# Moving the load of the constant bias rows of `q_aug` and `k_aug` from the GpSimd queue to the sync queue, by way of DRAM scratch

A Trainium2 kernel in raw Bass, reviewed for correctness before it was run.

## The reference

~~~python
import numpy as np
import jax
import jax.numpy as jnp
def _softmax(x, axis=-1):
    return jax.nn.softmax(x, axis=axis)
def _gelu(x):
    return jax.nn.gelu(x, approximate=True)
def _silu(x):
    return jax.nn.silu(x)
def _sigmoid(x):
    return jax.nn.sigmoid(x)
def _layernorm(x, axis=-1, eps=1e-05):
    m = jnp.mean(x, axis=axis, keepdims=True)
    v = jnp.var(x, axis=axis, keepdims=True)
    return (x - m) / jnp.sqrt(v + eps)
def _scatter_add(tgt, idx, src, axis=0):
    return tgt.at[idx].add(src)
def _segment_sum(src, seg, n):
    return jax.ops.segment_sum(src, seg, n)
kernel_name = 'mk_macaron_d1_jaxref_r4_e17090'
def setup_inputs(seed: int=0):
    np.random.seed(seed)
    _w = jnp.asarray
    def _L0_attn_setup():
        import jax, jax.numpy as jnp
        import numpy as np
        H = 16
        def _alibi_slopes(n):
            start = 2.0 ** (-2.0 ** (-(np.log2(n) - 3)))
            return np.array([start * start ** i for i in range(n)], dtype=np.float32)
        key = jax.random.key(seed)
        ks = jax.random.split(key, 6)
        B, L, C = (2, 512, 256)
        scale = 0.02
        return {'q': jax.random.normal(ks[0], (B, L, C), dtype=jnp.float32), 'Wq': jax.random.normal(ks[1], (C, C), dtype=jnp.float32) * scale, 'Wk': jax.random.normal(ks[2], (C, C), dtype=jnp.float32) * scale, 'Wv': jax.random.normal(ks[3], (C, C), dtype=jnp.float32) * scale, 'Wo': jax.random.normal(ks[4], (C, C), dtype=jnp.float32) * scale, 'bo': jax.random.normal(ks[5], (C,), dtype=jnp.float32) * scale}
    _L0_attn_in = _L0_attn_setup()
    def _L0_ffn_setup():
        import jax, jax.numpy as jnp
        import numpy as np
        DIM = 256
        HIDDEN = 768
        SCALE = 1.0 / 127.0
        def _dequant(w_int, dtype):
            return w_int.astype(dtype) * jnp.asarray(SCALE, dtype)
        key = jax.random.key(seed)
        k_x, k_g, k_u, k_d = jax.random.split(key, 4)
        x = jax.random.normal(k_x, (4, 512, DIM), dtype=jnp.float32)
        w_gate = jax.random.randint(k_g, (HIDDEN, DIM), -127, 128, dtype=jnp.int32)
        w_up = jax.random.randint(k_u, (HIDDEN, DIM), -127, 128, dtype=jnp.int32)
        w_down = jax.random.randint(k_d, (DIM, HIDDEN), -127, 128, dtype=jnp.int32)
        return {'x': x, 'w_gate': w_gate, 'w_up': w_up, 'w_down': w_down}
    _L0_ffn_in = _L0_ffn_setup()
    _d = {'L0_attn_q': _L0_attn_in['q'], 'L0_attn_Wq': _L0_attn_in['Wq'], 'L0_attn_Wk': _L0_attn_in['Wk'], 'L0_attn_Wv': _L0_attn_in['Wv'], 'L0_attn_Wo': _L0_attn_in['Wo'], 'L0_attn_bo': _L0_attn_in['bo'], 'L0_ffn_w_gate': _L0_ffn_in['w_gate'], 'L0_ffn_w_up': _L0_ffn_in['w_up'], 'L0_ffn_w_down': _L0_ffn_in['w_down']}
    _x0 = _d['L0_attn_q']
    _d['L0_attn_q'] = jax.random.normal(jax.random.fold_in(jax.random.key(seed), 1), (8, 512, 256), dtype=_x0.dtype)
    del _x0
    return _d
def reference(L0_attn_q, L0_attn_Wq, L0_attn_Wk, L0_attn_Wv, L0_attn_Wo, L0_attn_bo, L0_ffn_w_gate, L0_ffn_w_up, L0_ffn_w_down):
    def _L0_attn_ref(q, Wq, Wk, Wv, Wo, bo):
        import jax, jax.numpy as jnp
        import numpy as np
        H = 16
        def _alibi_slopes(n):
            start = 2.0 ** (-2.0 ** (-(np.log2(n) - 3)))
            return np.array([start * start ** i for i in range(n)], dtype=np.float32)
        B, L, C = q.shape
        D = C // H
        inv_sqrt_d = jnp.asarray(D, q.dtype) ** (-0.5)
        def proj(x, W):
            return (x @ W.T).reshape(B, L, H, D).transpose(0, 2, 1, 3)
        qh, kh, vh = (proj(q, Wq), proj(q, Wk), proj(q, Wv))
        pos = jnp.arange(L)
        rel = jnp.abs(pos[None, :] - pos[:, None]).astype(q.dtype)
        slopes = jnp.asarray(_alibi_slopes(H), dtype=q.dtype)
        bias = (-slopes)[:, None, None] * rel
        scores = jnp.einsum('bhld,bhsd->bhls', qh, kh) * inv_sqrt_d + bias[None]
        attn = jax.nn.softmax(scores, axis=-1)
        out = jnp.einsum('bhls,bhsd->bhld', attn, vh)
        out = out.transpose(0, 2, 1, 3).reshape(B, L, C)
        return out @ Wo.T + bo
    def _L0_ffn_ref(x, w_gate, w_up, w_down):
        import jax, jax.numpy as jnp
        import numpy as np
        DIM = 256
        HIDDEN = 768
        SCALE = 1.0 / 127.0
        def _dequant(w_int, dtype):
            return w_int.astype(dtype) * jnp.asarray(SCALE, dtype)
        wg = _dequant(w_gate, x.dtype)
        wu = _dequant(w_up, x.dtype)
        wd = _dequant(w_down, x.dtype)
        gate = jnp.einsum('bsd,hd->bsh', x, wg)
        up = jnp.einsum('bsd,hd->bsh', x, wu)
        h = jax.nn.silu(gate) * up
        return jnp.einsum('bsh,dh->bsd', h, wd)
    x = L0_attn_q
    x = x + 0.5 * _L0_ffn_ref(_layernorm(x, axis=-1), L0_ffn_w_gate, L0_ffn_w_up, L0_ffn_w_down)
    x = x + _L0_attn_ref(_layernorm(x, axis=-1), L0_attn_Wq, L0_attn_Wk, L0_attn_Wv, L0_attn_Wo, L0_attn_bo)
    x = x + 0.5 * _L0_ffn_ref(_layernorm(x, axis=-1), L0_ffn_w_gate, L0_ffn_w_up, L0_ffn_w_down)
    return x
_drawn_inputs = setup_inputs
def setup_inputs(seed=0):
    import zlib
    import numpy as np
    out = dict(_drawn_inputs(seed))
    spreads = {}
    factors = {'L0_attn_Wq': 35.652,
     'L0_attn_Wk': 35.332,
     'L0_attn_Wv': 34.73,
     'L0_attn_Wo': 34.803,
     'L0_attn_bo': 64.0}
    for name, (base, spread) in spreads.items():
        noise = np.random.default_rng([zlib.crc32(name.encode()), seed]).standard_normal(out[name].shape)
        drawn = base * np.exp(spread * noise) if base else spread * noise
        out[name] = jnp.asarray(drawn.astype(out[name].dtype))
    for name, factor in factors.items():
        out[name] = (out[name] * factor).astype(out[name].dtype)
    return out
~~~

## The kernel before

This version passed the check below.

Parts that the change does not touch are left out, as marked.

~~~python
from contextlib import ExitStack
import numpy as np
import concourse.bass as bass
from concourse import mybir
F32 = mybir.dt.float32
F32R = mybir.dt.float32r
I32 = mybir.dt.int32
ALU = mybir.AluOpType
ACT = mybir.ActivationFunctionType
P = 128
B, L, C = 8, 512, 256
H, D = 16, 16
FF = 768
TT = L // P
KC = C // P
FT = FF // P
QH = 4
NQ = H // QH
STEPS = 2 * TT
SEG = 64
NSEG = L // SEG
ROW_BIAS = 4 * D
ROW_MAX = ROW_BIAS + 4 * NSEG
ROWS = ROW_MAX + 2
PUTS = 16 * 4
DEQ = float(np.float32(1.0 / 127.0))
EXACT = 4096.0
EPS = 1e-5
MAGIC = float(0x5F3759DF)
NEWTON = 3
LINKS = 3 + 3 * NEWTON
LN_OPS = TT + TT + LINKS
# ... lines 33 to 40 left out
def tables():
    s = slopes()
    pos = np.arange(L, dtype=np.float64)
    centre = SEG * np.arange(NSEG) + (SEG - 1) / 2
    inside = (np.arange(L)[None, :] // SEG) == np.arange(NSEG)[:, None]
    one = inside.astype(np.float32)
    off = np.where(inside, pos[None, :] - centre[:, None], 0.0).astype(np.float32)
    qb = np.zeros((4 * NSEG, H, L), np.float32)
    for h in range(H):
        a_hi, a_lo = hi_lo(one * s[h])
# ... lines 51 to 61 left out
FILLS = {
# ... lines 63 to 69 left out
ALL_FILLS = list(FILLS.values())
BANKS_BEFORE = {"qk0_next": 0, "qk1_next": 1, "qk2_next": 2, "qk3_next": 3, "v0_next": 4, "v1_next": 5, "max0_next": 7}
FILLS_BEFORE = list(BANKS_BEFORE)
FIRST_FILLS = [f for f in ALL_FILLS if not f.endswith("_prev")]
LAST_FILLS = [f for f in ALL_FILLS if not f.endswith("_next") or f.startswith("xt")]
TAIL_FILLS = ["heads3_prev", "turn1_prev", "out0_prev", "out1_prev"]
TAIL_AT = {0: "heads3_prev", 2: "turn1_prev", 4: "out0_prev", 5: "out1_prev"}
WEIGHT_SCORES, WEIGHT_VALUES = 2, 4.4
LN_SHARE = 0.8
WEIGHTS = {"heads": 2, "max": 2, "turn": 2, "xt": 2, "qk": 6, "v": 6, "out": 6}
MAX_TILES = 2 * NQ * STEPS
MAX_LEAD = 28
def pieces(n, s):
    if s % 2 == 0:
        return ("scores", "half0", "half1")
    if (n, s - 1) in FILLS:
        return ("scores", "values", "half0", "half1")
    return ("scores", "half0", "half1", "values")
def spread_tiles():
    def weight(n, s, piece):
        share = LN_SHARE if n == 0 and s < 5 else 1
        if piece.startswith("half"):
            return WEIGHTS[FILLS[n, s].split("_")[0][:-1]] / 2 * share if (n, s) in FILLS else 0
        return (WEIGHT_SCORES if piece == "scores" else WEIGHT_VALUES) * share
    steps = [(n, s) for n in range(NQ) for s in range(STEPS)]
    whole = sum(weight(n, s, piece) for n, s in steps for piece in pieces(n, s))
    done, made, out = 0.0, 0, {}
    for n, s in steps:
        out[n, s] = []
        for piece in pieces(n, s):
            done += weight(n, s, piece)
            until = int(MAX_TILES * done / whole + 1e-6)
            out[n, s].append(until - made)
            made = until
    assert made == MAX_TILES
    return out
TILES_AT = spread_tiles()
SPLIT_POOL, SPLIT_DVE, HEADS, OUT = ("qk", "turn"), ("xt",), ("heads",), ("out",)
SPLIT = SPLIT_POOL + SPLIT_DVE
STAGED = SPLIT + HEADS + OUT
def count_before(b, name, kinds):
    def of(fills):
        return len([f for f in fills if f.startswith(kinds)])
    def at(fills):
        return of(fills[:fills.index(name)])
    if isinstance(b, int):
        if b < 0:
            return at(FILLS_BEFORE)
        if b == 0:
            return of(FILLS_BEFORE) + at(FIRST_FILLS)
        if b >= B - 1:
            until = of(FILLS_BEFORE) + of(FIRST_FILLS) + (B - 2) * of(ALL_FILLS)
            return until + (at(LAST_FILLS) if b == B - 1 else of(LAST_FILLS) + at(TAIL_FILLS))
    return b * of(ALL_FILLS) + (of(FILLS_BEFORE) + of(FIRST_FILLS) - of(ALL_FILLS) + at(ALL_FILLS))
def fill_no(b, name):
    return count_before(b, name, ("",))
def slot_of(b, name):
    assert len([f for f in ALL_FILLS if f.startswith(STAGED)]) % 2 == 0
    return count_before(b if isinstance(b, int) else 1, name, STAGED) % 2
def two_before(b, name):
    def of(fills):
        return [f for f in fills if f.startswith(STAGED)]
    if isinstance(b, int) and b < 0:
        fills, earlier = of(FILLS_BEFORE), []
    elif isinstance(b, int) and b == 0:
        fills, earlier = of(FIRST_FILLS), of(FILLS_BEFORE)
    elif isinstance(b, int) and b == B - 1:
        fills, earlier = of(LAST_FILLS), of(ALL_FILLS)
    elif isinstance(b, int) and b >= B:
        fills, earlier = TAIL_FILLS, of(LAST_FILLS)
    else:
        fills, earlier = of(ALL_FILLS), of(ALL_FILLS)
        assert of(FIRST_FILLS)[-2:] == earlier[-2:]
    i = fills.index(name)
    if i >= 2:
        return b, fills[i - 2]
    return (b - 1, earlier[i - 2]) if earlier else None
def build_program(nc, d_x, d_wgu, d_wdn, d_watt, d_bo, d_qb, d_kb, d_diag, d_eye, d_out):
    d_parts = nc.dram_tensor("parts_scratch", (NQ, 2, QH * D, 4, L), F32).ap()
    with ExitStack() as ctx:
        def sem(name):
            return ctx.enter_context(nc.semaphore(name))
        cursor = [-(-nc.sbuf_base // 32) * 32]
        def sb(name, shape, dt=F32, at=None):
            size = 4 * int(np.prod(shape[1:]))
            offset = cursor[0] if at is None else at
            if at is None:
                cursor[0] += -(-size // 32) * 32
            assert offset + size <= nc.sbuf_usable_end
            return nc.alloc_sbuf_tensor_at(name, shape, dt, offset=offset)
        def here():
            return cursor[0]
        x_sb = sb("x_sb", [P, B * TT * C])
        wgu_r = sb("wgu_r", [P, KC, 2 * FF], F32R, at=here())
        wgu = sb("wgu", [P, KC, 2 * FF])
        wdn_r = sb("wdn_r", [P, FT, C], F32R, at=here())
        wdn = sb("wdn", [P, FT, C])
        wqkv = sb("wqkv", [P, 2, KC, 3 * C], F32R)
        wo = sb("wo", [P, 2, KC, C], F32R)
        bo = sb("bo", [P, C])
        eye = sb("eye", [P, P])
        diag = sb("diag", [P, H, P])
        q_aug = sb("q_aug", [P, H, L], F32R)
        wgu_i = sb("wgu_i", [P, KC, 2 * FF], I32, at=here())
        wdn_i = sb("wdn_i", [P, FT, C], I32, at=here() + 4 * KC * 2 * FF)
        k_aug = sb("k_aug", [P, H, L], F32R)
        v_aug = sb("v_aug", [P, TT, H, 2 * D])
        xn = sb("xn", [P, TT, C])
        xnt = sb("xnt", [P, 2, KC, L], F32R)
        row_max = sb("row_max", [P, 2, TT, QH])
        max_in = sb("max_in", [P, TT, 2 * QH])
        den = sb("den", [P, 2, TT, QH, 1])
        stats = sb("stats", [P, 2, TT, 6])
        mean_var = sb("mean_var", [P, 2, TT, 2])
        var = sb("var", [P, 2, TT])
        rstd = sb("rstd", [P, 2, TT])
        newton = sb("newton", [P, 2, TT])
        kept_mean = sb("kept_mean", [P, B * TT])
        kept_rstd = sb("kept_rstd", [P, B * TT])
        w_max = sb("w_max", [P, KC + 2])
        w_top = sb("w_top", [P, 1])
        beyond = sb("beyond", [P, 1], I32)
        own = here()
        hid = sb("hid", [P, 2, L])
        hid_r = sb("hid_r", [P, 2, FT, L], F32R)
        gated = sb("gated", [P, 2, L])
        ffn_end = here()
        w_att = sb("w_att", [P, KC, 4 * C])
        cursor[0] = own
        probs = sb("probs", [P, 2, QH, L])
        parts1 = sb("parts1", [P, 2, 2, L], F32R)
        v_new = sb("v_new", [P, TT, C])
        max_row = sb("max_row", [2 * QH, L], F32R)
        assert here() <= ffn_end
        cursor[0] = ffn_end
        parts = [sb("parts0", [P, 2, 2, L], F32R), parts1]
        heads_t = sb("heads_t", [P, L])
        heads = sb("heads", [P, TT, C])
        att_t = sb("att_t", [P, 2, KC, L], F32R)
        stage = sb("stage", [P, 2, L])
        ps = ctx.enter_context(nc.psum_tensor("ps", [P, 8, L], F32))
        scores_at, max_at, pv, misc = 0, 4, ps[:, 6, :], 7
        gate_at, up_at, turn_at, y_at = 0, 2, 4, 6
        def first(b):
            return isinstance(b, int) and b == 0
        def max_bank(b, tile):
            if first(b) and tile < 2 * STEPS:
                return ps[:, (4, 5, 2, 3)[tile % 4], :], 4
            return ps[:, max_at + tile % 2, :], 2
        def bank_of(b, name):
            return ps[:, BANKS_BEFORE[name] if isinstance(b, int) and b < 0 else misc, :]
        x_in = [sem(f"x_loaded{b}") for b in range(B)]
        gu_in = [sem(f"gu_in{k}") for k in range(KC)]
        dn_in, eye_in, watt_in, att_in, aug_in, stored = (
            sem(n) for n in ("dn_in", "eye_in", "watt_in", "att_in", "aug_in", "stored"))
        w_ready, w_seen, w_reduced, beyond_ready = (sem(n) for n in ("w_ready", "w_seen", "w_reduced", "beyond_ready"))
        watt_hi, watt_ready, w_general = sem("watt_hi"), sem("watt_ready"), sem("w_general")
        ln_step, xn_ready, kept = sem("ln_step"), sem("xn_ready"), sem("kept")
        ffn = [{n: sem(f"{n}_{w}") for n in ("turned", "xnt_ready", "gate_done", "up_done", "gated_ready",
                                             "hid_ready", "hid_hi", "hid_lo", "xnt_hi", "y_done", "y_used")} for w in ("a", "c")]
        ones_set, bo_added = sem("ones_set"), sem("bo_added")
        filled, drained = sem("filled"), sem("drained")
        split_hi = sem("split_hi")
        done = {kinds: sem(f"{kinds[0]}_done") for kinds in (SPLIT_POOL, SPLIT_DVE, HEADS, OUT)}
        def wait_done(eng, b, name):
            kinds = next(k for k in done if name.startswith(k))
            eng.wait_ge(done[kinds], count_before(b, name, kinds) + 1)
        s1_done, s1_used = sem("s1_done"), sem("s1_used")
        neg_hi, neg_ready = sem("neg_hi"), sem("neg_ready")
        aug_done = [sem(f"aug_done{n}") for n in range(NQ)]
        parts_out = sem("parts_out")
        max_moved = sem("max_moved")
        st_done, exp_done, fixed = sem("st_done"), sem("exp_done"), sem("fixed")
        pv_done, heads_t_ready, den_ready, v_ready = (sem(n) for n in ("pv_done", "heads_t_ready", "den_ready", "v_ready"))
        block = ctx.enter_context(nc.Block())
        def wait(eng, s, value):
            if not (isinstance(value, int) and value <= 0):
                eng.wait_ge(s, value)
        def turns(eng, body):
            body(0)
            with eng.Fori(1, B - 1) as b:
                body(b)
            body(B - 1)
        def last(b):
            return isinstance(b, int) and b == B - 1
        def fills_of(b):
            return FIRST_FILLS if first(b) else LAST_FILLS if last(b) else ALL_FILLS
        def x_of(b, tile, n=1):
            at = b * (TT * C) + tile * C
            return x_sb[:, bass.ds(at, n * C)]
        def fill_parts(b, name):
            base = name.split("_")[0]
            seq = b + 1 if name.endswith("_next") else b - 1 if name.endswith("_prev") else b
            return seq, base[:-1], int(base[-1])
        def hi_and_lo(name):
            base = name.split("_")[0]
            kind, part = base[:-1], int(base[-1])
            if kind == "qk":
                return parts[part // 2][:, part % 2, 0, :], parts[part // 2][:, part % 2, 1, :]
            to = xnt if kind == "xt" else att_t
            return to[:, 0, part, :], to[:, 1, part, :]
        @block.sync
        def _(sp):
            sp.dma_start(x_sb[:, 0:TT * C], d_x[0]).then_inc(x_in[0], 16)
            for k in range(KC):
                sp.dma_start(wgu_i[:, k, :], d_wgu[k * P:(k + 1) * P, :]).then_inc(gu_in[k], 16)
            sp.dma_start(eye[:], d_eye).then_inc(eye_in, 16)
            sp.dma_start(wdn_i[:], d_wdn.rearrange("(k p) n -> p k n", p=P)).then_inc(dn_in, 16)
            for b in range(1, B):
                sp.dma_start(x_sb[:, b * TT * C:(b + 1) * TT * C], d_x[b]).then_inc(x_in[b], 16)
                if b == 1:
                    sp.dma_start(w_att[:], d_watt.rearrange("(k p) n -> p k n", p=P)).then_inc(watt_in, 16)
            sp.dma_start(bo[:], d_bo.to_broadcast([P, C])).then_inc(att_in, 16)
            sp.dma_start(diag[:], d_diag).then_inc(att_in, 16)
            def put_parts(quad, of=(0, 1)):
                these = slice((quad % 2) * QH * D, (quad % 2 + 1) * QH * D)
                for is_k in of:
                    for twice in range(2):
                        rows = slice(twice, 4, 2) if is_k else slice(2 * twice, 2 * twice + 2)
                        sp.dma_start(d_parts[quad, is_k, :, rows, :], parts[quad // 2][these, is_k, :, :].bitcast(F32)
                                     ).then_inc(parts_out, 16)
            def get_rows(quad, count):
                sp.wait_ge(parts_out, PUTS * count)
                for is_k, aug in ((0, q_aug), (1, k_aug)):
                    sp.dma_start(aug[0:ROW_BIAS, quad * QH:(quad + 1) * QH, :].bitcast(F32),
                                 d_parts[quad, is_k].rearrange("(h d) r t -> (d r) h t", h=QH)
                                 ).then_inc(aug_done[quad], 16)
            for quad in range(NQ):
                for is_k in range(2):
                    wait_done(sp, -1, f"qk{2 * (quad // 2) + is_k}_next")
                    put_parts(quad, (is_k,))
                get_rows(quad, quad + 1)
            def turn(b):
                for n in range(NQ):
                    if not last(b):
                        if n == 0:
                            wait_done(sp, b, "qk1_next")
                            put_parts(0)
                        elif n == 1:
                            put_parts(1)
                        elif n == 2:
                            wait_done(sp, b, "qk3_next")
                            put_parts(2)
                            put_parts(3)
                        sp.wait_ge(st_done, b * (NQ * STEPS) + (n + 1) * STEPS)
                        get_rows(n, NQ * (b + 1) + (n + 1 if n < 2 else NQ))
            turns(sp, turn)
            def store(b):
                sp.wait_ge(ffn[1]["y_used"], 2 * b + 2)
                sp.dma_start(d_out[b], x_of(b, 0, TT)).then_inc(stored, 16)
            for b in range(B):
                store(b)
            sp.wait_ge(stored, 16 * B)
        @block.gpsimd
        def _(pool):
            pool.wait_ge(w_seen, KC + 2)
            nc.gpsimd.partition_all_reduce(w_top[:, :], w_max[:, KC + 1:KC + 2], P, bass.bass_isa.ReduceOp.max).then_inc(w_reduced, 1)
            def lay_rows():
                pool.wait_ge(w_ready, KC + 1)
                pool.wait_ge(watt_ready, 1)
                for h in range(0, H, H // 2):
                    pool.dma_start(q_aug[ROW_BIAS:ROW_MAX, h:h + H // 2, :], d_qb[:, h:h + H // 2, :]).then_inc(aug_in, 16)
                    pool.dma_start(k_aug[ROW_BIAS:ROWS, h:h + H // 2, :],
                                   d_kb.rearrange("r (o t) -> r o t", o=1).to_broadcast([ROWS - ROW_BIAS, H // 2, L])
                                   ).then_inc(aug_in, 16)
                nc.gpsimd.memset(v_aug[:], 1.0).then_inc(ones_set, 1)
                pool.wait_ge(ones_set, 1)
            def split_hidden(w, b):
                s = ffn[w]
                for f in range(FT):
                    if w == 1 and first(b) and f - 1 in TAIL_AT:
                        take(B, TAIL_AT[f - 1])
                    pool.wait_ge(s["hid_hi"], FT * b + f + 1)
                    nc.gpsimd.tensor_tensor(hid_r[:, 1, f, :], hid[:, f % 2, :], hid_r[:, 0, f, :].bitcast(F32),
                                            ALU.subtract).then_inc(s["hid_lo"], 1)
                if w == 1 and first(b):
                    take(B, TAIL_AT[FT - 1])
                if w == 0 and first(b):
                    lay_rows()
            turns(pool, lambda b: split_hidden(0, b))
            def place_v(b, quad):
                nc.gpsimd.tensor_copy(
                    v_aug[:, :, quad * QH:(quad + 1) * QH, 0:D],
                    v_new[:, :, quad * QH * D:(quad + 1) * QH * D].rearrange("p t (g d) -> p t g d", g=QH),
                ).then_inc(v_ready, 1)
            def split(b, name):
                hi, lo = hi_and_lo(name)
                pool.wait_ge(split_hi, count_before(b, name, SPLIT) + 1)
                nc.gpsimd.tensor_tensor(lo, stage[:, slot_of(b, name), :], hi.bitcast(F32), ALU.subtract
                                        ).then_inc(done[SPLIT_POOL], 1)
            def add_out(b, name):
                seq, kind, part = fill_parts(b, name)
                pool.wait_ge(bo_added, TT * (seq + 1))
                pool.wait_ge(drained, fill_no(b, name) + 1)
                xs = x_of(seq, 2 * part, 2)
                nc.gpsimd.tensor_tensor(xs, stage[:, slot_of(b, name), :], xs, ALU.add).then_inc(done[OUT], 1)
            def take(b, name):
                if name.startswith(SPLIT_POOL):
                    split(b, name)
                elif name.startswith("out"):
                    add_out(b, name)
            for name in FILLS_BEFORE:
                take(-1, name)
            pool.wait_ge(drained, fill_no(-1, "v1_next") + 1)
            for quad in range(3):
                place_v(0, quad)
            pool.wait_ge(att_in, 16 * 2)
            def add_bo(b):
                pool.wait_ge(xn_ready, TT * (B + b) + TT)
                for tile in range(TT):
                    nc.gpsimd.tensor_tensor(x_of(b, tile), x_of(b, tile), bo[:], ALU.add).then_inc(bo_added, 1)
            add_bo(0)
            def turn(b):
                for n in range(NQ):
                    for s in range(STEPS):
                        kt, pair = s // 2, s % 2
                        g = b * (NQ * STEPS) + n * STEPS + s
                        if (n, s) == (0, 3) and not first(b):
                            pool.wait_ge(pv_done, b * (NQ * TT))
                        if (n, s) == (3, 0) and not last(b):
                            pool.wait_ge(pv_done, b * (NQ * TT) + 2 * TT)
                            pool.wait_ge(drained, fill_no(b, "v1_next") + 1)
                        if (n, s) == (3, 4) and not last(b):
                            pool.wait_ge(pv_done, b * (NQ * TT) + 3 * TT)
                        pool.wait_ge(exp_done, g + 1)
                        tile = probs[:, kt % 2, 2 * pair:2 * pair + 2, kt * P:(kt + 1) * P]
                        nc.gpsimd.tensor_tensor(tile, tile, diag[:, n * QH + 2 * pair:n * QH + 2 * pair + 2, :],
                                                ALU.mult).then_inc(fixed, 1)
                        if (n, s) == (0, 3):
                            place_v(b, 3)
                        if not last(b):
                            if (n, s) == (1, 0):
                                add_bo(b + 1)
                            if (n, s) == (3, 0):
                                place_v(b + 1, 0)
                                place_v(b + 1, 1)
                            if (n, s) == (3, 4):
                                place_v(b + 1, 2)
                        name = FILLS.get((n, s))
                        if name in fills_of(b):
                            take(b, name)
            turns(pool, turn)
            turns(pool, lambda b: split_hidden(1, b))
        @block.scalar
        def _(act):
            def ffn_turn(w, b):
# ... lines 416 to 435 left out
            def turned(w, b):
                s = ffn[w]
                for k in range(KC):
                    if w == 0 and isinstance(b, int) and b == B:
                        act.wait_ge(s["up_done"], FT * B)
                    act.wait_ge(s["turned"], 2 * b + k + 1 - 2 * w)
                    nc.scalar.copy(xnt[:, 0, k, :], ps[:, turn_at + k, :]).then_inc(s["xnt_hi"], 1)
            for k in range(KC):
                act.wait_ge(gu_in[k], 16)
                nc.scalar.copy(wgu_r[:, k, :], wgu_i[:, k, :]).then_inc(w_ready, 1)
            act.wait_ge(dn_in, 16)
            nc.scalar.copy(wdn_r[:], wdn_i[:]).then_inc(w_ready, 1)
            turned(0, 0)
            act.wait_ge(watt_in, 16)
# ... lines 450 to 452 left out
            def drain(b, name):
# ... lines 454 to 474 left out
                elif kind == "max":
# ... lines 476 to 479 left out
                    for i in range(2):
                        act.dma_start(q_aug[ROW_MAX + i:ROW_MAX + i + 1, part * QH:(part + 1) * QH, :].bitcast(F32),
                                      max_row[i * QH:(i + 1) * QH, :].bitcast(F32)).then_inc(max_moved, 16)
            for name in FILLS_BEFORE:
# ... lines 484 to 507 left out
        def _(dve):
# ... lines 509 to 549 left out
            def turned(w, b):
                s = ffn[w]
                for k in range(KC):
                    dve.wait_ge(s["xnt_hi"], 2 * b + k + 1 - 2 * w)
                    nc.vector.tensor_tensor(xnt[:, 1, k, :], ps[:, turn_at + k, :], xnt[:, 0, k, :].bitcast(F32),
# ... lines 555 to 615 left out
            def split_weights():
                dve.wait_ge(watt_hi, 2)
                nc.vector.tensor_tensor(wqkv[:, 1, :, :], w_att[:, :, 0:3 * C], wqkv[:, 0, :, :].bitcast(F32),
                                        ALU.subtract).then_inc(watt_ready, 1)
                nc.vector.tensor_tensor(wo[:, 1, :, :], w_att[:, :, 3 * C:4 * C], wo[:, 0, :, :].bitcast(F32),
                                        ALU.subtract).then_inc(watt_ready, 1)
            dve.wait_ge(x_in[0], 16)
            for tile in range(TT):
# ... lines 624 to 633 left out
            ln_apply(2 * TT, 0, range(TT))
            for k in range(1, KC):
                dve.wait_ge(gu_in[k], 16)
                largest(k, wgu_i[:, k, :])
            dve.wait_ge(dn_in, 16)
            largest(KC, wdn_i[:].rearrange("p k n -> p (k n)"))
            dve.wait_ge(w_seen, KC + 1)
            largest(KC + 1, w_max[:, 0:KC + 1])
            turned(0, 0)
            dve.wait_ge(w_reduced, 1)
            nc.vector.tensor_scalar(beyond[:, :], w_top[:, :], EXACT, None, ALU.is_gt).then_inc(beyond_ready, 1)
            dve.wait_ge(beyond_ready, 1)
            with dve.If(dve.value_load(beyond[0:1, 0:1], min_val=0, max_val=1) != 0):
                dve.wait_ge(w_ready, KC + 1)
                nc.vector.tensor_copy(wgu[:], wgu_i[:]).then_inc(w_general, 1)
                nc.vector.tensor_copy(wdn[:], wdn_i[:]).then_inc(w_general, 1)
# ... lines 650 to 681 left out
            def divide(b, name):
# ... lines 683 to 687 left out
                nc.vector.tensor_tensor(
                    heads[:, :, part * QH * D:(part + 1) * QH * D].rearrange("p t (g d) -> p t g d", g=QH),
                    got[:, :, :, 0:D], den[:, part % 2, :, :, :].to_broadcast([P, TT, QH, D]), ALU.mult
                ).then_inc(done[HEADS], 1)
            row_maxima(0, -MAX_LEAD, 0)
# ... lines 693 to 737 left out
        def _(pe):
            def matmul(out, lhs, rhs, start, stop, **k):
                return nc.tensor.matmul(out, lhs, rhs, start=start, stop=stop, **k)
            def turn_x(w, b):
# ... lines 742 to 745 left out
                else:
                    wait(pe, s["xnt_ready"], 2 * b)
                for k in range(KC):
                    for t in range(TT):
                        ins = nc.tensor.transpose(ps[:, turn_at + k, t * P:(t + 1) * P],
                                                  xn[:, t, k * P:(k + 1) * P], eye[:])
                    ins.then_inc(s["turned"], 1)
            def split_products(out, lhs, lhs_at, rhs, rhs_at, halves=range(KC)):
                for k in halves:
                    for a, c in ((0, 0), (0, 1), (1, 0)):
                        ins = matmul(out, lhs[:, a, k, lhs_at], rhs[:, c, k, rhs_at], (k, a, c) == (0, 0, 0),
                                     (k, a, c) == (KC - 1, 1, 0))
                return ins
            def fill(b, name, halves=(0, 1)):
# ... lines 760 to 820 left out
            def gate_up(weights, dtype, s, b):
                for f in range(FT):
                    wait(pe, s["hid_ready"], FT * b + f - 1)
                    for which, at, done in ((0, gate_at, "gate_done"), (1, up_at, "up_done")):
                        w0 = which * FF + f * P
                        for k in range(KC):
                            for part in range(2):
                                moving = xnt[:, part, k, :]
                                ins = matmul(ps[:, at + f % 2, :], weights[:, k, w0:w0 + P],
                                             moving if dtype == F32R else moving.bitcast(F32),
                                             k == 0 and part == 0, k == KC - 1 and part == 1)
                        ins.then_inc(s[done], 1)
                    if s is ffn[1] and first(b) and f in TAIL_AT:
                        fill(B, TAIL_AT[f])
                    if s is ffn[0] and last(b) and f == FT - 2:
                        turn_x(0, b + 1)
            def down(weights, dtype, w, b):
                s = ffn[w]
                for f in range(FT):
                    if f == 3 and not last(b):
                        turn_x(w, b + 1)
                    if f == 2 and last(b) and w == 0:
                        pe.wait_ge(s["xnt_ready"], 2 * (B + 1))
                        pe.wait_ge(s["hid_ready"], FT * B)
                        pe.wait_ge(watt_ready, 2)
                        fill(-1, "qk0_next")
                        fill(-1, "qk1_next")
                    for part in range(2):
                        pe.wait_ge(s["hid_lo" if part else "hid_hi"], FT * b + f + 1)
                        for t in range(TT):
                            out = ps[:, y_at + t // 2, (t % 2) * C:(t % 2 + 1) * C]
                            tokens = hid_r[:, part, f, t * P:(t + 1) * P]
                            ins = matmul(out, tokens if dtype == F32R else tokens.bitcast(F32), weights[:, f, :],
                                         f == 0 and part == 0 and t % 2 == 0, f == FT - 1 and part == 1,
                                         skip_group_check=True)
                            if f == FT - 1 and part == 1 and t % 2 == 1:
                                ins.then_inc(s["y_done"], 1)
            pe.wait_ge(eye_in, 16)
            turn_x(0, 0)
            pe.wait_ge(w_ready, KC + 1)
            pe.wait_ge(beyond_ready, 1)
            general = pe.value_load(beyond[0:1, 0:1], min_val=0, max_val=1)
            turns(pe, lambda b: ffn_turn(0, b))
            def scores_for_max(b, start, stop):
                for k in range(start, stop):
                    tile = k + MAX_LEAD
                    if last(b) and tile >= MAX_TILES:
                        return
                    quad, u = (tile // (2 * STEPS)) % NQ, tile % (2 * STEPS)
                    seq = b + tile // MAX_TILES
                    h, t = quad * QH + u // TT, u % TT
                    if u == 0:
                        pe.wait_ge(aug_done[quad], (seq + 1) * (16 * 2))
                    bank, back = max_bank(b, tile)
                    wait(pe, s1_used, b * MAX_TILES + tile + 1 - back)
                    matmul(bank, q_aug[0:ROW_MAX, h, t * P:(t + 1) * P], k_aug[0:ROW_MAX, h, :],
                           True, True).then_inc(s1_done, 1)
            def weigh_values(quad_no, quad, kt, seq):
                pe.wait_ge(fixed, quad_no * STEPS + 2 * kt + 2)
                if kt == 0:
                    pe.wait_ge(v_ready, seq * NQ + quad + 1)
                    wait(pe, heads_t_ready, quad_no)
                for g in range(QH):
                    ins = matmul(pv[32 * g:32 * g + 32, :], v_aug[:, kt, quad * QH + g, :], probs[:, kt % 2, g, :],
                                 kt == 0, kt == TT - 1, skip_group_check=True)
                ins.then_inc(pv_done, 1)
            for name in FILLS_BEFORE[2:-1]:
                fill(-1, name)
            pe.wait_ge(aug_in, 16 * 4)
            pe.wait_ge(drained, fill_no(-1, FILLS_BEFORE[-1]))
            pe.wait_ge(ffn[0]["y_used"], 2 * B)
            scores_for_max(0, -MAX_LEAD, 2 * STEPS - MAX_LEAD)
            fill(-1, FILLS_BEFORE[-1])
            scores_for_max(0, 2 * STEPS - MAX_LEAD, 0)
            def turn(b):
                made = 0
                for n in range(NQ):
                    for s in range(STEPS):
                        kt, pair = s // 2, s % 2
                        quad_no = b * NQ + n
                        g = quad_no * STEPS + s
                        if s == 0:
                            pe.wait_ge(max_moved, (quad_no + 1) * (16 * 2))
                        wait(pe, exp_done, g - 1)
                        for i in range(2):
                            h = n * QH + 2 * pair + i
                            ins = matmul(ps[:, scores_at + 2 * pair + i, :], k_aug[0:ROWS, h, kt * P:(kt + 1) * P],
                                         q_aug[0:ROWS, h, :], True, True)
                        ins.then_inc(st_done, 1)
                        name = FILLS.get((n, s))
                        for piece, count in zip(pieces(n, s), TILES_AT[n, s]):
                            if piece == "values" and s > 1:
                                weigh_values(quad_no, n, (s - 3) // 2, b)
                            elif piece == "values" and not (first(b) and n == 0):
                                weigh_values(quad_no - 1, (n - 1) % NQ, TT - 1, b)
                            elif piece.startswith("half") and name in fills_of(b):
                                fill(b, name, (int(piece[-1]),))
                            scores_for_max(b, made, made + count)
                            made += count
            turns(pe, turn)
            weigh_values(B * NQ - 1, NQ - 1, TT - 1, B - 1)
            pe.wait_ge(exp_done, B * NQ * STEPS)
            turns(pe, lambda b: ffn_turn(1, b))
def kernel(**inputs):
    import concourse.bacc as bacc
    from concourse.bass_utils import run_bass_kernel_spmd
    def laid(a):
        return np.ascontiguousarray(a)
    x = np.asarray(inputs["L0_attn_q"])
    arrays = {
        "x_in": laid(x.reshape(B, TT, P, C).transpose(0, 2, 1, 3)).reshape(B, P, TT * C),
        "w_gate_up": laid(np.concatenate([np.asarray(inputs["L0_ffn_w_gate"]).T,
                                          np.asarray(inputs["L0_ffn_w_up"]).T], axis=1)),
        "w_down": laid(np.asarray(inputs["L0_ffn_w_down"]).T),
        "w_att": laid(np.concatenate([np.asarray(inputs[f"L0_attn_W{n}"]).T for n in "qkvo"], axis=1)),
        "b_out": laid(np.asarray(inputs["L0_attn_bo"]).reshape(1, C)),
        **tables(),
    }
    nc = bacc.Bacc("TRN2", target_bir_lowering=False, num_devices=1, dynamic_dma_scratch_size=4096)
    args = [nc.dram_tensor(n, a.shape, mybir.dt.from_np(a.dtype), kind="ExternalInput").ap() for n, a in arrays.items()]
    args.append(nc.dram_tensor("x_out", (B, P, TT * C), F32, kind="ExternalOutput").ap())
    build_program(nc, *args)
    out = run_bass_kernel_spmd(nc, [arrays], core_ids=[0]).results[0]["x_out"]
    return laid(out.reshape(B, P, TT, C).transpose(0, 2, 1, 3)).reshape(B, L, C)
~~~

## The change

The constant ALiBi rows of `q_aug` and `k_aug` were laid by four casting DMAs that GpSimd issued after its first round of hidden splits. This version copies the tables into two DRAM scratch tensors, then has the sync engine write each set of rows with one plain DMA through a float32 view, as the projected rows already are. GpSimd keeps only the memset of ones in `v_aug`. The rows land early, under the first feed-forward, and GpSimd no longer spends time generating their descriptors.

~~~diff
--- before.py
+++ after.py
@@ -145,8 +145,10 @@
         return b, fills[i - 2]
     return (b - 1, earlier[i - 2]) if earlier else None
 def build_program(nc, d_x, d_wgu, d_wdn, d_watt, d_bo, d_qb, d_kb, d_diag, d_eye, d_out):
     d_parts = nc.dram_tensor("parts_scratch", (NQ, 2, QH * D, 4, L), F32).ap()
+    d_qrows = nc.dram_tensor("q_rows_scratch", (4 * NSEG, H, L), F32).ap()
+    d_krows = nc.dram_tensor("k_rows_scratch", (ROWS - ROW_BIAS, L), F32).ap()
     with ExitStack() as ctx:
         def sem(name):
             return ctx.enter_context(nc.semaphore(name))
         cursor = [-(-nc.sbuf_base // 32) * 32]
@@ -221,8 +223,9 @@
         x_in = [sem(f"x_loaded{b}") for b in range(B)]
         gu_in = [sem(f"gu_in{k}") for k in range(KC)]
         dn_in, eye_in, watt_in, att_in, aug_in, stored = (
             sem(n) for n in ("dn_in", "eye_in", "watt_in", "att_in", "aug_in", "stored"))
+        rows_in = sem("rows_in")
         w_ready, w_seen, w_reduced, beyond_ready = (sem(n) for n in ("w_ready", "w_seen", "w_reduced", "beyond_ready"))
         watt_hi, watt_ready, w_general = sem("watt_hi"), sem("watt_ready"), sem("w_general")
         ln_step, xn_ready, kept = sem("ln_step"), sem("xn_ready"), sem("kept")
         ffn = [{n: sem(f"{n}_{w}") for n in ("turned", "xnt_ready", "gate_done", "up_done", "gated_ready",
@@ -278,10 +281,18 @@
             for b in range(1, B):
                 sp.dma_start(x_sb[:, b * TT * C:(b + 1) * TT * C], d_x[b]).then_inc(x_in[b], 16)
                 if b == 1:
                     sp.dma_start(w_att[:], d_watt.rearrange("(k p) n -> p k n", p=P)).then_inc(watt_in, 16)
+            sp.dma_start(d_qrows, d_qb).then_inc(rows_in, 16)
+            sp.dma_start(d_krows, d_kb).then_inc(rows_in, 16)
             sp.dma_start(bo[:], d_bo.to_broadcast([P, C])).then_inc(att_in, 16)
             sp.dma_start(diag[:], d_diag).then_inc(att_in, 16)
+            sp.wait_ge(w_ready, KC + 1)
+            sp.wait_ge(rows_in, 16 * 2)
+            sp.dma_start(q_aug[ROW_BIAS:ROW_MAX, :, :].bitcast(F32), d_qrows).then_inc(aug_in, 16)
+            sp.dma_start(k_aug[ROW_BIAS:ROWS, :, :].bitcast(F32),
+                         d_krows.rearrange("r (o t) -> r o t", o=1).to_broadcast([ROWS - ROW_BIAS, H, L])
+                         ).then_inc(aug_in, 16)
             def put_parts(quad, of=(0, 1)):
                 these = slice((quad % 2) * QH * D, (quad % 2 + 1) * QH * D)
                 for is_k in of:
                     for twice in range(2):
@@ -323,16 +334,10 @@
         @block.gpsimd
         def _(pool):
             pool.wait_ge(w_seen, KC + 2)
             nc.gpsimd.partition_all_reduce(w_top[:, :], w_max[:, KC + 1:KC + 2], P, bass.bass_isa.ReduceOp.max).then_inc(w_reduced, 1)
-            def lay_rows():
+            def lay_ones():
                 pool.wait_ge(w_ready, KC + 1)
-                pool.wait_ge(watt_ready, 1)
-                for h in range(0, H, H // 2):
-                    pool.dma_start(q_aug[ROW_BIAS:ROW_MAX, h:h + H // 2, :], d_qb[:, h:h + H // 2, :]).then_inc(aug_in, 16)
-                    pool.dma_start(k_aug[ROW_BIAS:ROWS, h:h + H // 2, :],
-                                   d_kb.rearrange("r (o t) -> r o t", o=1).to_broadcast([ROWS - ROW_BIAS, H // 2, L])
-                                   ).then_inc(aug_in, 16)
                 nc.gpsimd.memset(v_aug[:], 1.0).then_inc(ones_set, 1)
                 pool.wait_ge(ones_set, 1)
             def split_hidden(w, b):
                 s = ffn[w]
@@ -344,9 +349,9 @@
                                             ALU.subtract).then_inc(s["hid_lo"], 1)
                 if w == 1 and first(b):
                     take(B, TAIL_AT[FT - 1])
                 if w == 0 and first(b):
-                    lay_rows()
+                    lay_ones()
             turns(pool, lambda b: split_hidden(0, b))
             def place_v(b, quad):
                 nc.gpsimd.tensor_copy(
                     v_aug[:, :, quad * QH:(quad + 1) * QH, 0:D],
@@ -885,9 +890,9 @@
                                  kt == 0, kt == TT - 1, skip_group_check=True)
                 ins.then_inc(pv_done, 1)
             for name in FILLS_BEFORE[2:-1]:
                 fill(-1, name)
-            pe.wait_ge(aug_in, 16 * 4)
+            pe.wait_ge(aug_in, 16 * 2)
             pe.wait_ge(drained, fill_no(-1, FILLS_BEFORE[-1]))
             pe.wait_ge(ffn[0]["y_used"], 2 * B)
             scores_for_max(0, -MAX_LEAD, 2 * STEPS - MAX_LEAD)
             fill(-1, FILLS_BEFORE[-1])
~~~

## The check

The check is the build for the chip, then a run in the instruction-level simulator with its race detector on. The run must end, and the outputs must be finite and agree with the reference within bounds. The ways it can end:

A. it passes
B. a data race: two accesses to the same memory (SBUF, PSUM or DRAM) that nothing orders, a PSUM bank conflict among them
C. a semaphore race: a wait that different increments can meet, or an increment or clear that is not ordered with a wait and can change what the wait sees
D. deadlock or hang: instructions wait on each other for ever, whether the build finds the cycle, the simulator stops, or the run times out
E. NaN or inf turns up in an output or on the way
F. wrong values: finite, but they differ from the reference by more than the check allows
G. a read of memory that was never written or still holds another tile's data, or an access out of bounds
H. the build refuses the kernel: no space, an operand or instruction that the hardware rules do not allow, or a check of the builder such as low-precision accumulation
I. the chip stops the program with an error

## The review, before the run

**Aliasing of the target.** `wgu_i` is placed with `at=here()` directly after `q_aug`, and `wdn_i` follows it. Neither moves the cursor, so `k_aug` starts at the same address. The integers take 4·2·1536 = 12 KiB plus 4·6·256 = 6 KiB per partition. `k_aug` takes 32 KiB, so all 18 KiB of integers lie inside it. The new DMA to `k_aug[ROW_BIAS:ROWS, :, :]` covers partitions 64 to 97 across the full row, and so overwrites integer weights there. It must follow every read of them.

**Readers of the integers.**
- ACT copies them to `wgu_r` and `wdn_r`, adding 3 to `w_ready`.
- DVE scans them for the largest value: `largest(k, wgu_i[:, k, :])` and `largest(KC, wdn_i[:]...)`. These are tracked by `w_seen`.
- DVE reads them again in the general branch, `nc.vector.tensor_copy(wgu[:], wgu_i[:])` and its `wdn` twin.

**What ordered these before.** Pool began with `pool.wait_ge(w_seen, KC + 2)`. `lay_rows` then waited for `w_ready` at 3 and `watt_ready` at 1. `watt_ready` is raised by DVE in `split_weights`, which by its inputs and the old wait appears to follow the scans and the branch. Both kinds of DVE read were therefore covered.

**What orders them now.** SP waits only for `sp.wait_ge(w_ready, KC + 1)` and `sp.wait_ge(rows_in, 16 * 2)`.
- `w_ready` at 3 proves that ACT finished. Before those copies ACT waits only on `gu_in[k]` and `dn_in`, never on DVE.
- `rows_in` proves that two DRAM copies landed.
- SP has no earlier wait.

Nothing therefore connects the DVE scans to the DMA that overwrites their source. DVE does the layer norm of batch 0 before `largest(KC, ...)`, so ACT can be ahead of it.

In time the DMA probably comes late. It sits behind 3.5 MiB of `x`, 1 MiB of `w_att` and the 1 MiB table copy, so the values would likely be right. A queue's length is not an order, though. The Trainium skill's architecture overview says engines run in parallel and synchronise only through semaphores. A detector that follows semaphores should report a write after an unordered read. This is the place that deserves the least trust.

The general branch has the same hole, and an overwrite there would corrupt the weights. The drawn weights are at most 127, below `EXACT`, so it is not taken.

**Checked and found safe.**
- Scratch: both DRAM copies add 16 to `rows_in`, and the wait for 32 precedes both reads.
- `aug_in`: two DMAs add 32 and PE waits for `16 * 2`. No partial mix can satisfy it.
- `q_aug` rows 64 to 95 alias nothing live. The max rows at 96 and 97 are other partitions of `q_aug`.
- `get_rows` writes partitions 0 to 63 of `k_aug`, also over the integers. It follows the qk fills, and PE issued those after `pe.wait_ge(watt_ready, 2)`.
- `v_aug` starts 32 KiB beyond the integers' base, so `lay_ones` no longer needs `watt_ready`.
- Deadlock: the loads that ACT needs are issued before SP blocks, and `w_ready` does not depend on SP's later work.
- Shapes: `d_qb` is (32, 16, 512) and `d_kb` is (34, 512). Both match the scratch tensors and the broadcast.
- Dtype: the float32 view makes both sides equal, so no cast is asked of the sync queue. The Trainium skill's DMA page gives casts to GpSimd alone.
- Numerics: the values of `d_qb` come from `hi_lo`, so losing the rounding cast there should cost almost nothing.

**Smaller doubt.** The build may require that float32r matmul operands come from a rounding producer. Projected rows already pass through float32 DRAM scratch in the same way. These rows, however, start from an external input, so a check that traces further back could object.

Chances: A 0.13, B 0.73, C 0.02, D 0.01, E 0.01, F 0.02, G 0.01, H 0.06, I 0.01.

Forecast: B

## The result

The version failed with a data race.

~~~text
RaceCondition: Single-core race (core 0)
WRITE(k_aug_62) without proper synchronization with prior op READ(wgu_i_60) which is DVE instruction #15, but this WRITE is only synchronized with DVE instructions through #0. The current op is SDMA packets on HWDGE queue of SP (qSPDynamicHW) engines 0,1 (#18 on engine 0).
Prior Instruction I-1915 : DVE TensorReduce wait:S[gu_in0]>=16 out=[dt.float32@w_max_76_set:[[4, 128], [1, 1]]] in=[dt.int32@wgu_i_60_set:[[3072, 128], [1, 1536]]] op=AluOpType.max axis=AxisListType.X apply_absolute_value=True  update:S[w_seen]++1
Current Instruction I-115 :  SP DMACopy out=[dt.float32@k_aug_62_set+524288:[[8192, 34], [512, 16], [1, 512]]] in=[dt.float32@k_rows_scratch_set:[[512, 34], [0, 16], [1, 512]]] queue=qSPDynamicHW mode=Copy oob_is_err=True cce_op=AluOpType.bypass single_packet=False ant_dge_precooked=True  update:S[aug_in]+=16
~~~

## The repair

A later version passed the same check. Against the failing version:

~~~diff
--- before.py
+++ after.py
@@ -280,18 +280,19 @@
             sp.dma_start(wdn_i[:], d_wdn.rearrange("(k p) n -> p k n", p=P)).then_inc(dn_in, 16)
             for b in range(1, B):
                 sp.dma_start(x_sb[:, b * TT * C:(b + 1) * TT * C], d_x[b]).then_inc(x_in[b], 16)
                 if b == 1:
                     sp.dma_start(w_att[:], d_watt.rearrange("(k p) n -> p k n", p=P)).then_inc(watt_in, 16)
             sp.dma_start(d_qrows, d_qb).then_inc(rows_in, 16)
             sp.dma_start(d_krows, d_kb).then_inc(rows_in, 16)
             sp.dma_start(bo[:], d_bo.to_broadcast([P, C])).then_inc(att_in, 16)
             sp.dma_start(diag[:], d_diag).then_inc(att_in, 16)
+            sp.wait_ge(watt_ready, 1)
             sp.wait_ge(w_ready, KC + 1)
             sp.wait_ge(rows_in, 16 * 2)
             sp.dma_start(q_aug[ROW_BIAS:ROW_MAX, :, :].bitcast(F32), d_qrows).then_inc(aug_in, 16)
             sp.dma_start(k_aug[ROW_BIAS:ROWS, :, :].bitcast(F32),
                          d_krows.rearrange("r (o t) -> r o t", o=1).to_broadcast([ROWS - ROW_BIAS, H, L])
                          ).then_inc(aug_in, 16)
             def put_parts(quad, of=(0, 1)):
                 these = slice((quad % 2) * QH * D, (quad % 2 + 1) * QH * D)
                 for is_k in of:
~~~

## Why

**The overlap.** `wgu_i` is placed with `at=here()` just before `k_aug`, and the cursor does not move, so both start at the same address. `wgu_i` takes 4·2·1536 = 12288 bytes per partition. `wdn_i` takes the next 4·6·256 = 6144 bytes. `k_aug` takes 4·16·512 = 32768 bytes, so it covers both.

The moved DMA writes `k_aug[ROW_BIAS:ROWS, :, :]`. In the message its offset is 524288 = 64·8192, so it starts at partition 64, with 34 partitions and the whole row. The read named is `in=[dt.int32@wgu_i_60_set:[[3072, 128], [1, 1536]]]`. It is the scan of the first half of `wgu_i`, with its result in column 0 of `w_max`. The two share partitions 64 to 97, bytes 0 to 6143.

**What ordered them before.** GpSimd issued the DMAs. Its stream began with `pool.wait_ge(w_seen, KC + 2)`, which is 4: two scans of `wgu_i`, one of `wdn_i`, one over their results. `lay_rows` then waited for `w_ready` at 3 and `watt_ready` at 1. All three waits stood on the stream that issued the DMA.

**What is lost.** On the sync engine only `sp.wait_ge(w_ready, KC + 1)` and `sp.wait_ge(rows_in, 16 * 2)` precede the DMA. `w_ready` is raised by the scalar engine's copies, which wait only for `gu_in[k]` and `dn_in`. `rows_in` is raised by two DRAM copies. Neither passes through the vector engine. Hence the tool says the write "is only synchronized with DVE instructions through #0", while the scan is DVE instruction #15. The `w_seen` wait still stands on GpSimd, but does not order this DMA on the sync engine.

**The repair.** The one new line is `sp.wait_ge(watt_ready, 1)`. The vector engine raises `watt_ready` in `split_weights`. Before its last scan it waits for `w_seen` at `KC + 1`, so once it is past that point all three integer scans have finished. The repaired version passed, so the detector accepts that the first `watt_ready` comes after the scans. This is a real order and cures the fault: it puts back an edge that the change had dropped. It adds no cycle. The loads of `x`, `w_att`, `bo` and `diag` are all issued above the new wait, and the run ended.

**What has nothing to do with it.** The scratch tensors, `rows_in`, the float32 views and the lower count `pe.wait_ge(aug_in, 16 * 2)` are unchanged in the passing version. So is `lay_ones` without `watt_ready`: `v_aug` begins 32768 bytes above the start of the integers, which take 18432 bytes. The DMA into `q_aug` touches no integers.

**What is not settled.** The message names one read. The scans of the other half and of `wdn_i` had the same gap, but no run names them. The copies `nc.vector.tensor_copy(wgu[:], wgu_i[:])` and its `wdn` twin read the integers too. With weights of at most 127, read intact, that branch is not taken, and the call of `split_weights` stands in lines left out. Its order against the branch is not shown by these runs. A wait for `w_seen` at `KC + 2` on the sync engine should cover the scans but not the branch (not run). How much later the rows land with the repair was not measured.

## On a chip

It could do harm on a chip, because nothing but timing keeps the DMA behind the scans. By the code, a scan that met float rows would read their bits as large int32 values, could push `w_top` past `EXACT` and so take the general branch, which then copies the overwritten integers. The Trainium skill's architecture overview says engines synchronise only through semaphores; how often the DMA would really be early is shown by nothing here, and in the tool's report the read was the prior operation.

## The review in hindsight

The forecast was right, and so was the cause. The deciding step was to list every reader of the aliased integers, then ask what each remaining wait proves: "`w_ready` at 3 proves that ACT finished", followed by "Nothing therefore connects the DVE scans to the DMA that overwrites their source." The tool says the same with "through #0".

One step was looser than it looks. "The drawn weights are at most 127, below `EXACT`, so it is not taken" holds only if the scans read true integers. The race under discussion is one that could replace those integers with float bits before the scan, and then the branch could be taken. This did not alter the forecast.

The doubt about a check on the source of float32r operands is closed by the repaired version, which feeds the same rows through the same views and passed.

## What to carry to other kernels

When an instruction moves to another engine's stream, list every wait above it on the old stream, including those at the head of the block and those inside helper functions, and find for each that the instruction relied on an equal on the new stream, or a wait there that proves the same. For a buffer that shares its address with another, list all readers of the older tensor on all engines; a semaphore raised by one reader does not by itself prove anything about those on other engines. A long queue of earlier DMAs is not an order, and here the race detector reported the missing edge although the read was the prior operation.
